# A change to a kernel

A Trainium2 kernel in raw Bass. Each change is traced through the code before it is run; then its result is given, and at the end why.

## The kernel

This version passes the check below. Parts that the changes do not touch are left out, as marked.

~~~python
import concourse.bass as bass
from concourse import mybir
from contextlib import ExitStack
fp32 = mybir.dt.float32
fp32r = mybir.dt.float32r
i32 = mybir.dt.int32
ALU = mybir.AluOpType
ACT = mybir.ActivationFunctionType
LN_EPS = 1e-5
PI = 3.14159265358979
PI_BELOW = 3.1415925
TWO_PI = (6.28125, 1.9350051879882812e-3, 3.0199159819388e-7)
ROUND = 12582912.0
def conditioned_residual_stack(
    nc: bass.Bass,
    xT: bass.AP,
    subject: bass.AP,
    category: bass.AP,
    language: bass.AP,
    delta_t: bass.AP,
    W0T: bass.AP,
    b0: bass.AP,
# ... lines 23 to 33 left out
):
    B, P, C, N = xT.shape
    S, D = b0.shape
    K = b2.shape[0]
    L, A = b1T.shape[1], b1T.shape[0]
    XB, WB, BB, X3B, OB = 4, 3, 2, 4, 3
    LAST = B - 1
    WD = C * D
    PERIOD, AHEAD = 12, 4
    ctx = ExitStack()
    with ctx:
        def sb(name, shape, dt=fp32):
            return ctx.enter_context(nc.sbuf_tensor(name, shape, dt))
        def pb(name, shape):
            return ctx.enter_context(nc.psum_tensor(name, shape, fp32))
        def sem(name):
            return ctx.enter_context(nc.semaphore(name))
        wup_sb = sb("wup_sb", [A, L * D])
        bup_sb = sb("bup_sb", [P, L * D])
        gamma_sb = sb("gamma_sb", [P, L * D])
        beta_sb = sb("beta_sb", [P, L * D])
        b1_sb = sb("b1_sb", [A, L])
        ident = sb("ident", [P, P])
        signed_swap = sb("signed_swap", [N, N])
        ids = sb("ids", [1, 6 * B], i32)
        cos1 = sb("cos1", [N, B])
        sin1 = sb("sin1", [N, B])
        eps = sb("eps", [N, 1])
# ... lines 62 to 71 left out
        w2_hi = sb("w2_hi", [P, WD], fp32r)
        w2_lo = sb("w2_lo", [P, WD], fp32r)
        b2_in = [sb(f"b2_in{i}", [P, D]) for i in range(BB)]
        w1_in = [sb(f"w1_in{i}", [P, C * A]) for i in range(2)]
        x1 = sb("x1", [N, D])
        mix = sb("mix", [N, N])
        x2T_hi = sb("x2T_hi", [P, C * N], fp32r)
        x2T_lo = sb("x2T_lo", [P, C * N], fp32r)
        x3 = [sb(f"x3_{i}", [N, D]) for i in range(X3B)]
        x3b = [sb(f"x3b{i}", [N, D]) for i in range(2)]
        x3T = sb("x3T", [P, C * N])
        hT = sb("hT", [A, N])
        yb = [sb(f"yb{i}", [N, D]) for i in range(OB)]
        stats = sb("stats", [N, 6])
        mean_var = sb("mean_var", [N, 2])
        var_eps = sb("var_eps", [N, 1])
        rstd = sb("rstd", [N, 1])
        ps_l0 = pb("ps_l0", [N, D])
        ps_mix = pb("ps_mix", [P, C * N])
        ps_l2 = pb("ps_l2", [N, D])
        ps_x3T = pb("ps_x3T", [P, C * N])
        ps_y = [pb(f"ps_y{i}", [N, D]) for i in range(2)]
        ps_hT = pb("ps_hT", [A, N])
        ps_diag = pb("ps_diag", [N, N])
        stats_cols = sb("stats_cols", [P, 16])
        icols = stats_cols[:, 8:12].bitcast(i32)
        cols = stats_cols[:, 0:5]
        dt_col = stats_cols[:, 5:6]
        key_col, rank, earlier = (stats_cols[:, n:n + 1] for n in (12, 13, 14))
        irows = x3[0][:, 0:2 * B].bitcast(i32)
        place_row = x3[0][:, 2 * B:3 * B]
        subject_row = x3[0][:, 3 * B:4 * B]
        key_row = x3T[:, 0:B]
        compared = x3T[:, B:2 * B]
        same = x3T[:, 2 * B:3 * B]
        onehot = hT[:, :]
        reached = mix[:, :]
        F = N // 2
        amp_row, freq_row, sin_of, cos_of = (x3[1][:, n * N:(n + 1) * N] for n in range(4))
        ang, turns, angle_sin, angle_cos = (x1[:, n * F:(n + 1) * F] for n in range(4))
        power, sine, cosine = (x3[2][:, n * F:(n + 1) * F] for n in range(3))
        subjects_loaded = sem("subjects_loaded")
        small_loaded = sem("small_loaded")
        bup_loaded = sem("bup_loaded")
        wup_loaded = sem("wup_loaded")
        b1_loaded = sem("b1_loaded")
        beta_loaded = sem("beta_loaded")
        gamma_loaded = sem("gamma_loaded")
        w0_loaded = sem("w0_loaded")
        x_loaded = [sem(f"x_loaded{i}") for i in range(XB)]
        w2_loaded = [sem(f"w2_loaded{i}") for i in range(WB)]
        b2_loaded = [sem(f"b2_loaded{i}") for i in range(BB)]
        w1_loaded = [sem(f"w1_loaded{i}") for i in range(2)]
        out_stored = [sem(f"out_stored{i}") for i in range(OB)]
        zeroed = sem("zeroed")
        consts_made = sem("consts_made")
# ... lines 128 to 130 left out
        ids_made = sem("ids_made")
# ... lines 132 to 153 left out
        mix_made = sem("mix_made")
        x2T_hi_made = sem("x2T_hi_made")
        x2T_lo_made = sem("x2T_lo_made")
        w2_folded = sem("w2_folded")
        w2_hi_made = sem("w2_hi_made")
        w2_lo_made = sem("w2_lo_made")
        x3_made = sem("x3_made")
        x3T_made = sem("x3T_made")
        hT_made = sem("hT_made")
        x3bias_made = sem("x3bias_made")
        x3beta_made = sem("x3beta_made")
        y_made = sem("y_made")
        stats_made = sem("stats_made")
        mean_made = sem("mean_made")
        var_eps_made = sem("var_eps_made")
        rstd_made = sem("rstd_made")
        scaled_made = sem("scaled_made")
        out_made = sem("out_made")
        block = ctx.enter_context(nc.Block())
        def sample_of(eng, s):
            return eng.value_load(ids[0:1, bass.ds(s, 1)], min_val=0, max_val=B - 1)
        def subject_of(eng, s):
            return eng.value_load(ids[0:1, bass.ds(B + s, 1)], min_val=0, max_val=S - 1)
        def category_of(eng, s):
            return eng.value_load(ids[0:1, bass.ds(2 * B + s, 1)], min_val=0, max_val=K - 1)
        def language_of(eng, s):
            return eng.value_load(ids[0:1, bass.ds(3 * B + s, 1)], min_val=0, max_val=L - 1)
        def is_first(eng, s):
            return eng.value_load(ids[0:1, bass.ds(4 * B + s, 1)], min_val=0, max_val=1)
        def ordinal_of(eng, s):
            return eng.value_load(ids[0:1, bass.ds(5 * B + s, 1)], min_val=1, max_val=S)
        def diagonal_of(tile):
            return bass.AP(tile[:, :].tensor, 0, [[WD, P], [D + P, C], [1, P]])
        def landed(s, n):
            return 16 * (s // n + 1)
        halves = (slice(0, WD // 2), slice(WD // 2, WD))
        @block.sync
        def _(sp):
            sp.dma_start(irows[:, B:2 * B], subject.partition_broadcast(P)).then_inc(subjects_loaded, 16)
            for n, ids_dram in ((2, category), (3, language)):
                sp.dma_start(icols[:, n:n + 1], ids_dram.rearrange("a b -> b a")).then_inc(small_loaded, 16)
            sp.sem_inc(w0_lo_made, 2)
            sp.sem_inc(b0_made, 1)
            def loads_of(j, s, n):
                return (s - j) * (16 // n) + 16 * (j // n) + 16
            def fetch_w0(sub):
                sp.dma_start(w0_in[:, :], W0T[bass.ds(sub, 1)].rearrange("o p c d -> p (o c d)")).then_inc(w0_loaded, 16)
                sp.dma_start(b0_in[:, :], b0[bass.ds(sub, 1)].rearrange("o d -> (o d)").partition_broadcast(P))\
                    .then_inc(w0_loaded, 16)
            def load_w0(s):
                first, sub, ordinal = is_first(sp, s), subject_of(sp, s), ordinal_of(sp, s)
                with sp.If(first):
                    sp.wait_ge(w0_lo_made, 2 * ordinal)
                    sp.wait_ge(b0_made, ordinal)
                    fetch_w0(sub)
            def load_x(s, k, j):
                if k >= XB:
                    sp.wait_ge(x_lo_made, s - XB + 1)
                sp.dma_start(x_in[j % XB][:, :], xT[bass.ds(sample_of(sp, s), 1)].rearrange("o p c n -> p (o c n)"))\
                    .then_inc(x_loaded[j % XB], 16)
            def load_w2(s, k, j):
                cat = category_of(sp, s) if k > 0 else sp.value_load(icols[0:1, 2:3], min_val=0, max_val=K - 1)
                if k >= WB:
                    sp.wait_ge(w2_lo_made, 2 * s - 2 * WB + 2)
                sp.dma_start(w2_in[j % WB][:, :], W2[bass.ds(cat, 1)].rearrange("o p c d -> p (o c d)"))\
                    .then_inc(w2_loaded[j % WB], 16)
            def load_b2(s, k, j):
                cat = category_of(sp, s) if k > 0 else sp.value_load(icols[0:1, 2:3], min_val=0, max_val=K - 1)
                if k >= BB:
                    sp.wait_ge(x3_made, s - BB + 1)
                sp.dma_start(b2_in[j % BB][:, :], b2[bass.ds(cat, 1)].rearrange("o d -> (o d)").partition_broadcast(P))\
                    .then_inc(b2_loaded[j % BB], 16)
            def load_w1(s, k, j):
                lang = language_of(sp, s) if k > 0 else sp.value_load(icols[0:1, 3:4], min_val=0, max_val=L - 1)
                if k >= 2:
                    sp.wait_ge(hT_done, s - 1)
                sp.dma_start(w1_in[j % 2][:, :], W1[:, bass.ds(lang, 1)].rearrange("p o c a -> p (o c a)"))\
                    .then_inc(w1_loaded[j % 2], 16)
            def store_out(s, j):
                sample = sample_of(sp, s)
                sp.wait_ge(out_made, s + 1)
                sp.dma_start(out[bass.ds(sample, 1)].rearrange("o n d -> n (o d)"), yb[j % OB][:, :])\
                    .then_inc(out_stored[j % OB], 16)
            sp.dma_start(x_in[0][:, :], xT[0:1].rearrange("o p c n -> p (o c n)")).then_inc(x_loaded[0], 16)
            sp.wait_ge(subjects_loaded, 16)
            fetch_w0(sp.value_load(irows[0:1, B:B + 1], min_val=0, max_val=S - 1))
            sp.wait_ge(small_loaded, 16 * 6)
            load_w2(0, 0, 0)
            load_b2(0, 0, 0)
            load_w1(0, 0, 0)
            sp.wait_ge(ids_made, 2)
            load_x(1, 1, 1)
            load_w2(1, 1, 1)
            load_b2(1, 1, 1)
            load_w1(1, 1, 1)
            load_x(2, 2, 2)
            load_w0(1)
            load_w2(2, 2, 2)
            load_x(3, 3, 3)
            load_w0(2)
            load_w0(3)
            def step(s, k, j):
                if k < LAST - 2:
                    load_w2(s + 3, k + 3, j + 3)
                if k < LAST - 1:
                    load_b2(s + 2, k + 2, j + 2)
                if k >= 2:
                    store_out(s - 2, j - 2)
                if k < LAST - 3:
                    load_x(s + 4, k + 4, j + 4)
                    load_w0(s + 4)
                if k < LAST - 1:
                    load_w1(s + 2, k + 2, j + 2)
# ... lines 267 to 278 left out
        def _(pool):
            pool.iota(icols[:, 0:1], pattern=[[0, 1]], base=0, channel_multiplier=1).then_inc(places_made, 1)
            pool.iota(irows[:, 0:B], pattern=[[1, B]], base=0, channel_multiplier=0).then_inc(places_made, 1)
            pool.memset(ident[:, :], 0.0).then_inc(zeroed, 1)
            pool.memset(signed_swap[:, :], 0.0).then_inc(zeroed, 1)
            pool.memset(minus_half[:, :], -0.5).then_inc(zeroed, 1)
            pool.memset(eps[:, :], LN_EPS).then_inc(zeroed, 1)
            pool.wait_ge(zeroed, 4)
            pool.affine_select(out=ident[:, :], in_=ident[:, :], compare_op=ALU.not_equal, fill=1.0,
                               base=0, pattern=[[-1, P]], channel_multiplier=1).then_inc(consts_made, 1)
            pairs = signed_swap[:, :].rearrange("p (f e) -> p e f", e=2)
            pool.affine_select(out=pairs[:, 1], in_=pairs[:, 1], compare_op=ALU.not_equal, fill=1.0,
                               base=0, pattern=[[-2, N // 2]], channel_multiplier=1).then_inc(consts_made, 1)
            pool.affine_select(out=pairs[:, 0], in_=pairs[:, 0], compare_op=ALU.not_equal, fill=-1.0,
                               base=-1, pattern=[[-2, N // 2]], channel_multiplier=1).then_inc(consts_made, 1)
            pool.wait_ge(consts_made, 3)
            def powers(places):
                n = places.stop - places.start
                pool.tensor_tensor(power[:, places], amp_row[:, 2 * places.start:2 * places.stop:2],
                                   dt_col.broadcast_to([P, n]), ALU.pow).then_inc(power_made, 1)
            def fold_w0(s):
                if s == 0:
                    pool.wait_ge(w0_loaded, 32)
                    pool.tensor_tensor(diagonal_of(w0_in), diagonal_of(w0_in),
                                       ident[:, :].unsqueeze(1).broadcast_to([P, C, P]), ALU.add).then_inc(w0_folded, 1)
                    return
                first = is_first(pool, s)
                with pool.If(first):
                    ordinal = ordinal_of(pool, s)
                    pool.wait_ge(w0_loaded, 32 * ordinal)
                    pool.tensor_tensor(diagonal_of(w0_in), diagonal_of(w0_in),
                                       ident[:, :].unsqueeze(1).broadcast_to([P, C, P]), ALU.add).then_inc(w0_folded, 1)
            def fold_w2(s):
                pool.wait_ge(w2_loaded[s % WB], landed(s, WB))
                pool.tensor_tensor(diagonal_of(w2_in[s % WB]), diagonal_of(w2_in[s % WB]),
                                   ident[:, :].unsqueeze(1).broadcast_to([P, C, P]), ALU.add).then_inc(w2_folded, 1)
            def rest_of_x(s):
                pool.wait_ge(x_hi_made, s + 1)
                pool.tensor_tensor(x_lo[s % 2][:, :], x_in[s % XB][:, :], x_hi[s % 2][:, :].bitcast(fp32),
                                   ALU.subtract).then_inc(x_lo_made, 1)
            def inverse_deviation(s):
                pool.wait_ge(mean_made, s + 1)
                pool.tensor_tensor(var_eps[:, :], mean_var[:, 1:2], eps[:, :], ALU.add).then_inc(var_eps_made, 1)
                if s >= 1:
                    pool.wait_ge(out_made, s)
                pool.wait_ge(var_eps_made, s + 1)
                pool.tensor_tensor(rstd[:, :], var_eps[:, :], minus_half[:, :], ALU.pow).then_inc(rstd_made, 1)
            def add_up_bias(s, lang):
                pool.wait_ge(x3_made, s + 1)
                if s >= 2:
                    pool.wait_ge(y_made, s - 1)
                pool.tensor_tensor(x3b[s % 2][:, :], x3[s % X3B][:, :], bup_sb[:, bass.ds(lang * D, D)], ALU.add)\
                    .then_inc(x3bias_made, 1)
            def add_beta(s, lang):
                pool.wait_ge(x3T_done, s + 1)
                pool.wait_ge(x3bias_made, s + 1)
                pool.tensor_tensor(x3[s % X3B][:, :], x3[s % X3B][:, :], beta_sb[:, bass.ds(lang * D, D)], ALU.add)\
                    .then_inc(x3beta_made, 1)
            pool.wait_ge(small_loaded, 16 * 6)
            powers(slice(0, F // 2))
            rest_of_x(0)
            fold_w0(0)
            powers(slice(F // 2, F))
            fold_w2(0)
            pool.wait_ge(ids_made, 2)
            rest_of_x(1)
            fold_w2(1)
            fold_w0(1)
            fold_w0(2)
            pool.wait_ge(bup_loaded, 16)
            lang = None
            for s in range(B):
                if s >= 2:
                    inverse_deviation(s - 2)
                if s < LAST - 1:
                    pool.wait_ge(w2_lo_made, 2 * s + 2)
                    rest_of_x(s + 2)
                    fold_w2(s + 2)
                lang_before, lang = lang, language_of(pool, s)
                add_up_bias(s, lang)
                if s == 1:
                    pool.wait_ge(beta_loaded, 16)
                if s >= 1:
                    add_beta(s - 1, lang_before)
                if s < LAST - 2:
                    fold_w0(s + 3)
            add_beta(LAST, lang)
            inverse_deviation(LAST - 1)
            inverse_deviation(LAST)
        @block.scalar
        def _(act):
            act.dma_start(dt_col, delta_t.rearrange("a b -> b a")).then_inc(small_loaded, 16)
            act.dma_start(amp_row, amp_tok.rearrange("n o -> (n o)").partition_broadcast(P)).then_inc(small_loaded, 16)
            act.dma_start(freq_row, freq_tok.rearrange("n o -> (n o)").partition_broadcast(P)).then_inc(small_loaded, 16)
            act.dma_start(icols[:, 1:2], subject.rearrange("a b -> b a")).then_inc(small_loaded, 16)
            act.dma_start(b1_sb[:, :], b1T).then_inc(b1_loaded, 16)
            def table(rows_dram):
                return rows_dram.rearrange("l d -> (l d)").partition_broadcast(P)
            def make_diag(s):
                if s >= 1:
                    act.wait_ge(mix_made, s)
                act.activation(ps_diag[:, :], ident[:, :], ACT.Copy, scale=cos1[:, s:s + 1]).then_inc(diag_made, 1)
            def round_x(s):
                if s >= 2:
                    act.wait_ge(l0_done, s - 1)
                act.wait_ge(x_loaded[s % XB], landed(s, XB))
                act.activation(x_hi[s % 2][:, :], x_in[s % XB][:, :], ACT.Copy).then_inc(x_hi_made, 1)
            def convert_w0():
                for n, half in enumerate(halves):
                    act.activation(w0_hi[:, half], w0_in[:, half], ACT.Copy).then_inc(w0_hi_made[n], 1)
                act.activation(b0_sb[:, :], b0_in[:, :], ACT.Copy).then_inc(b0_made, 1)
            def round_w0(s):
                if s == 0:
                    act.wait_ge(w0_folded, 1)
                    convert_w0()
                    return
                first = is_first(act, s)
                with act.If(first):
                    ordinal = ordinal_of(act, s)
                    act.wait_ge(w0_folded, ordinal)
                    act.wait_ge(l0_done, s)
                    act.wait_ge(x1_made, s)
                    convert_w0()
            def round_w2(s, n):
                if n == 0:
                    act.wait_ge(w2_folded, s + 1)
                    if s >= 1:
                        act.wait_ge(w2_lo_made, 2 * s)
                        act.wait_ge(l2_hi_done, s)
                act.activation(w2_hi[:, halves[n]], w2_in[s % WB][:, halves[n]], ACT.Copy).then_inc(w2_hi_made, 1)
            def round_x2T(s):
                if s >= 1:
                    act.wait_ge(l2_done, s)
                act.wait_ge(mix_done, s + 1)
                act.activation(x2T_hi[:, :], ps_mix[:, :], ACT.Copy).then_inc(x2T_hi_made, 1)
            def relu_hT(s, lang):
                if s >= 1:
                    act.wait_ge(up_done, s)
                act.wait_ge(hT_done, s + 1)
                act.activation(hT[:, :], ps_hT[:, :], ACT.Relu, bias=b1_sb[:, bass.ds(lang, 1)]).then_inc(hT_made, 1)
            def copy_x3T(s):
                if s >= 1:
                    act.wait_ge(hT_done, s)
                act.wait_ge(x3T_done, s + 1)
                act.activation(x3T[:, :], ps_x3T[:, :], ACT.Copy).then_inc(x3T_made, 1)
            round_x(0)
            act.wait_ge(w0_loaded, 32)
            act.dma_start(bup_sb[:, :], table(bup)).then_inc(bup_loaded, 16)
            act.dma_start(wup_sb[:, :], Wup.rearrange("p l d -> p (l d)")).then_inc(wup_loaded, 16)
            round_w0(0)
            act.dma_start(beta_sb[:, :], table(beta)).then_inc(beta_loaded, 16)
            act.dma_start(gamma_sb[:, :], table(gamma)).then_inc(gamma_loaded, 16)
            act.wait_ge(angles_reduced, 1)
            act.activation(sine, angle_sin, ACT.Sin).then_inc(trig_made, 1)
            act.wait_ge(angles_reduced, 2)
            act.activation(cosine, angle_cos, ACT.Sin).then_inc(trig_made, 1)
            act.wait_ge(coef_sorted, 1)
            act.activation(sin1[:, :], ps_mix[:, 0:B], ACT.Copy).then_inc(coef_made, 1)
            act.wait_ge(coef_made, 2)
            act.wait_ge(consts_made, 3)
            make_diag(0)
            round_w2(0, 0)
            round_w2(0, 1)
            round_x(1)
            round_x2T(0)
            round_w0(1)
            make_diag(1)
            act.wait_ge(b1_loaded, 16)
            for s in range(B):
                if s >= 1:
                    relu_hT(s - 1, language_of(act, s - 1))
                if s < LAST - 1:
                    round_x(s + 2)
                    make_diag(s + 2)
                if s < LAST:
                    round_w2(s + 1, 0)
                    round_w2(s + 1, 1)
                if s < LAST - 1:
                    round_w0(s + 2)
                copy_x3T(s)
                if s < LAST:
                    round_x2T(s + 1)
            relu_hT(LAST, language_of(act, LAST))
        @block.vector
        def _(dve):
            chain = [0]
            def link(ins):
                chain[0] += 1
                ins.then_inc(chained, 1)
                dve.wait_ge(chained, chain[0])
            dve.wait_ge(subjects_loaded, 16)
            dve.wait_ge(small_loaded, 16 * 6)
            dve.wait_ge(places_made, 2)
            link(dve.tensor_copy(cols[:, 0:4], icols[:, :]))
            link(dve.tensor_copy(place_row, irows[:, 0:B]))
            link(dve.tensor_copy(subject_row, irows[:, B:2 * B]))
# ... lines 475 to 485 left out
            link(dve.tensor_reduce(rank, compared, mybir.AxisListType.X, ALU.add))
            dve.tensor_scalar(onehot, place_row, rank, None, ALU.is_equal).then_inc(onehot_made, 1)
            dve.tensor_scalar(reached, place_row, rank, None, ALU.is_ge).then_inc(onehot_made, 1)
            link(dve.tensor_scalar(compared, place_row, cols[:, 0:1], None, ALU.is_lt))
            link(dve.tensor_scalar(same, subject_row, cols[:, 1:2], None, ALU.is_equal))
            link(dve.tensor_tensor(same, same, compared, ALU.mult))
            link(dve.tensor_reduce(earlier, same, mybir.AxisListType.X, ALU.add))
            dve.tensor_scalar(cols[:, 4:5], earlier, 0.0, None, ALU.is_equal).then_inc(onehot_made, 1)
            link(dve.tensor_scalar(ang, freq_row[:, ::2], dt_col, None, ALU.mult))
            for red, shift in ((angle_sin, 0.0), (angle_cos, 0.25)):
                link(dve.tensor_scalar(turns, ang, 0.5 / PI, shift, ALU.mult, ALU.add))
                link(dve.tensor_scalar(turns, turns, ROUND, None, ALU.add))
                link(dve.tensor_scalar(turns, turns, ROUND, None, ALU.subtract))
                link(dve.scalar_tensor_tensor(out=red, in0=turns, scalar=-TWO_PI[0], in1=ang,
                                              op0=ALU.mult, op1=ALU.add))
                for part in TWO_PI[1:]:
                    link(dve.scalar_tensor_tensor(out=red, in0=turns, scalar=-part, in1=red,
                                                  op0=ALU.mult, op1=ALU.add))
                link(dve.tensor_scalar(red, red, shift * 2 * PI, None, ALU.add))
                dve.tensor_scalar(red, red, PI_BELOW, -PI_BELOW, ALU.min, ALU.max).then_inc(angles_reduced, 1)
            dve.wait_ge(sorted_done, 1)
            dve.tensor_copy(ids[:, 0:4 * B], ps_x3T[0:1, :]).then_inc(ids_made, 1)
            dve.tensor_copy(ids[:, 4 * B:6 * B], ps_l2[0:1, 0:2 * B]).then_inc(ids_made, 1)
            dve.wait_ge(consts_made, 3)
            def coefficients():
                dve.wait_ge(power_made, 2)
                dve.wait_ge(trig_made, 2)
                for wide, trig in ((sin_of, sine), (cos_of, cosine)):
                    dve.tensor_tensor(wide.rearrange("p (f e) -> p f e", e=2),
                                      power.unsqueeze(2).broadcast_to([P, F, 2]),
                                      trig.unsqueeze(2).broadcast_to([P, F, 2]), ALU.mult).then_inc(coef_wide, 1)
            def make_mix(s):
                if s >= 1:
                    dve.wait_ge(mix_done, s)
                dve.wait_ge(diag_made, s + 1)
                dve.scalar_tensor_tensor(out=mix[:, :], in0=signed_swap[:, :], scalar=sin1[:, s:s + 1],
                                         in1=ps_diag[:, :], op0=ALU.mult, op1=ALU.add).then_inc(mix_made, 1)
            def split_w0(n, ordinal):
                half = halves[n]
                dve.wait_ge(w0_hi_made[n], ordinal)
                dve.tensor_tensor(w0_lo[:, half], w0_in[:, half], w0_hi[:, half].bitcast(fp32),
                                  ALU.subtract).then_inc(w0_lo_made, 1)
            def rest_of_w0(s, first):
                with dve.If(first):
                    ordinal = ordinal_of(dve, s)
                    dve.wait_ge(l0_done, s)
                    split_w0(0, ordinal)
                    split_w0(1, ordinal)
            def rest_of_w2(s, n):
                half = halves[n]
                if s >= 1 and n == 0:
                    dve.wait_ge(l2_done, s)
                dve.wait_ge(w2_hi_made, 2 * s + n + 1)
                dve.tensor_tensor(w2_lo[:, half], w2_in[s % WB][:, half], w2_hi[:, half].bitcast(fp32),
                                  ALU.subtract).then_inc(w2_lo_made, 1)
            def finish_l0(s):
                if s >= 1:
                    dve.wait_ge(mix_done, s)
                dve.wait_ge(l0_done, s + 1)
                dve.tensor_tensor(x1[:, :], ps_l0[:, :], b0_sb[:, :], ALU.add).then_inc(x1_made, 1)
            def rest_of_x2T(s):
                if s >= 1:
                    dve.wait_ge(l2_done, s)
                dve.wait_ge(x2T_hi_made, s + 1)
                dve.tensor_tensor(x2T_lo[:, :], ps_mix[:, :], x2T_hi[:, :].bitcast(fp32), ALU.subtract)\
                    .then_inc(x2T_lo_made, 1)
            def finish_l2(s):
                dve.wait_ge(b2_loaded[s % BB], landed(s, BB))
                dve.wait_ge(l2_done, s + 1)
                dve.tensor_tensor(x3[s % X3B][:, :], ps_l2[:, :], b2_in[s % BB][:, :], ALU.add).then_inc(x3_made, 1)
            def statistics(s):
                y = ps_y[s % 2]
                dve.wait_ge(x3bias_made, s + 1)
                dve.wait_ge(up_done, s + 1)
                dve.tensor_tensor(y[:, :], y[:, :], x3b[s % 2][:, :], ALU.add).then_inc(y_made, 1)
                dve.wait_ge(y_made, s + 1)
                dve.bn_stats(stats[:, :], y[:, :]).then_inc(stats_made, 1)
                dve.wait_ge(stats_made, s + 1)
                dve.bn_aggr(mean_var[:, :], stats[:, :]).then_inc(mean_made, 1)
            def centre(s):
                lang = language_of(dve, s)
                y = ps_y[s % 2]
                dve.wait_ge(mean_made, s + 1)
                dve.scalar_tensor_tensor(out=y[:, :], in0=y[:, :], scalar=mean_var[:, 0:1],
                                         in1=gamma_sb[:, bass.ds(lang * D, D)],
                                         op0=ALU.subtract, op1=ALU.mult).then_inc(scaled_made, 1)
            def finish_norm(s):
                if s >= OB:
                    dve.wait_ge(out_stored[s % OB], landed(s, OB) - 16)
                dve.wait_ge(x3beta_made, s + 1)
                dve.wait_ge(scaled_made, s + 1)
                dve.wait_ge(rstd_made, s + 1)
                dve.scalar_tensor_tensor(out=yb[s % OB][:, :], in0=ps_y[s % 2][:, :], scalar=rstd[:, 0:1],
                                         in1=x3[s % X3B][:, :], op0=ALU.mult, op1=ALU.add).then_inc(out_made, 1)
            split_w0(0, 1)
            coefficients()
            split_w0(1, 1)
            dve.wait_ge(coef_sorted, 1)
            dve.tensor_scalar(cos1[:, :], ps_hT[:, :], 1.0, None, ALU.add).then_inc(coef_made, 1)
            dve.wait_ge(coef_made, 2)
            make_mix(0)
# ... lines 587 to 608 left out
            centre(LAST - 1)
            finish_norm(LAST - 1)
            statistics(LAST)
            centre(LAST)
            finish_norm(LAST)
        @block.tensor
        def _(pe):
            pe.wait_ge(onehot_made, 3)
            for n in range(4):
                pe.matmul(ps_x3T[0:1, n * B:(n + 1) * B], cols[:, n:n + 1], onehot, start=True, stop=True)
            pe.matmul(ps_l2[0:1, 0:B], cols[:, 4:5], onehot, start=True, stop=True)
            pe.matmul(ps_l2[0:1, B:2 * B], cols[:, 4:5], reached, start=True, stop=True).then_inc(sorted_done, 1)
            def sort_coefficients():
                pe.wait_ge(coef_wide, 2)
                pe.matmul(ps_mix[:, 0:B], sin_of, onehot, start=True, stop=True)
                pe.matmul(ps_hT[:, :], cos_of, onehot, start=True, stop=True).then_inc(coef_sorted, 1)
            def l0_front(s):
                if s == 0:
                    pe.wait_ge(w0_hi_made[0], 1)
                    pe.wait_ge(w0_hi_made[1], 1)
                if s == 1:
                    pe.wait_ge(diag_made, 2)
                if s >= 1:
                    pe.wait_ge(x1_made, s)
                pe.wait_ge(x_hi_made, s + 1)
                for c in range(C):
                    pe.matmul(ps_l0[:, :], x_hi[s % 2][:, c * N:(c + 1) * N], w0_hi[:, c * D:(c + 1) * D],
                              start=(c == 0), stop=False)
                pe.wait_ge(x_lo_made, s + 1)
                for c in range(C // 2):
                    pe.matmul(ps_l0[:, :], x_lo[s % 2][:, c * N:(c + 1) * N], w0_hi[:, c * D:(c + 1) * D],
                              start=False, stop=False)
            def l0_back(s):
                for c in range(C // 2, C):
                    pe.matmul(ps_l0[:, :], x_lo[s % 2][:, c * N:(c + 1) * N], w0_hi[:, c * D:(c + 1) * D],
                              start=False, stop=False)
                if s == 0:
                    pe.wait_ge(b0_made, 2)
                    pe.wait_ge(w0_lo_made, 4)
                for c in range(C):
                    mm = pe.matmul(ps_l0[:, :], x_hi[s % 2][:, c * N:(c + 1) * N], w0_lo[:, c * D:(c + 1) * D],
                                   start=False, stop=(c == C - 1))
                mm.then_inc(l0_done, 1)
            def rotate(s):
                if s >= 1:
                    pe.wait_ge(x2T_lo_made, s)
                pe.wait_ge(mix_made, s + 1)
                pe.wait_ge(x1_made, s + 1)
                for c in range(C):
                    mm = pe.matmul(ps_mix[:, c * N:(c + 1) * N], x1[:, c * P:(c + 1) * P], mix[:, :],
                                   start=True, stop=True)
                mm.then_inc(mix_done, 1)
            def l2(s):
                if s >= 1:
                    pe.wait_ge(x3_made, s)
                pe.wait_ge(w2_hi_made, 2 * s + 2)
                pe.wait_ge(x2T_hi_made, s + 1)
# ... lines 666 to 669 left out
                for c in range(C):
                    mm = pe.matmul(ps_l2[:, :], x2T_lo[:, c * N:(c + 1) * N], w2_hi[:, c * D:(c + 1) * D],
                                   start=False, stop=False)
                mm.then_inc(l2_hi_done, 1)
                for c in range(C):
                    if c in (0, C // 2):
                        pe.wait_ge(w2_lo_made, 2 * s + 1 + c // (C // 2))
                    mm = pe.matmul(ps_l2[:, :], x2T_hi[:, c * N:(c + 1) * N], w2_lo[:, c * D:(c + 1) * D],
                                   start=False, stop=(c == C - 1))
                mm.then_inc(l2_done, 1)
            def transpose_x3(s):
                if s >= 1:
                    pe.wait_ge(x3T_made, s)
                pe.wait_ge(x3_made, s + 1)
                for c in range(C):
                    mm = pe.transpose(ps_x3T[:, c * N:(c + 1) * N], x3[s % X3B][:, c * P:(c + 1) * P], ident[:, :])
                mm.then_inc(x3T_done, 1)
            def down(s):
                pe.wait_ge(w1_loaded[s % 2], landed(s, 2))
                if s >= 1:
                    pe.wait_ge(hT_made, s)
                pe.wait_ge(x3T_made, s + 1)
                for c in range(C):
                    mm = pe.matmul(ps_hT[:, :], w1_in[s % 2][:, c * A:(c + 1) * A], x3T[:, c * N:(c + 1) * N],
                                   start=(c == 0), stop=(c == C - 1))
                mm.then_inc(hT_done, 1)
            def up(s, lang):
                if s >= 2:
                    pe.wait_ge(out_made, s - 1)
                pe.wait_ge(hT_made, s + 1)
                pe.matmul(ps_y[s % 2][:, :], hT[:, :], wup_sb[:, bass.ds(lang * D, D)], start=True, stop=True)\
                    .then_inc(up_done, 1)
            l0_front(0)
            sort_coefficients()
            l0_back(0)
            pe.wait_ge(coef_made, 2)
            rotate(0)
            pe.wait_ge(ids_made, 2)
            for s in range(B):
                lang_before = language_of(pe, s - 1) if s >= 1 else None
                if s < LAST:
                    l0_front(s + 1)
                l2(s)
                if s < LAST:
                    l0_back(s + 1)
                transpose_x3(s)
# ... lines 716 to 723 left out
def kernel(**inputs):
# ... lines 725 to 730 left out
    B, N, D = x.shape
    P = 128
    C = D // P
    def feature_major(w):
        n, _, cols = w.shape
        return w.reshape(n, C, P, cols).transpose(0, 2, 1, 3)
# ... lines 737 to 758 left out
    for name in arrays:
        arrays[name] = _np.ascontiguousarray(arrays[name])
        args.append(nc.dram_tensor(name, arrays[name].shape, _mybir.dt.from_np(arrays[name].dtype),
                                   kind="ExternalInput").ap())
    args.append(nc.dram_tensor("out", (B, N, D), fp32, kind="ExternalOutput").ap())
# ... lines 764 to 767 left out
~~~

## The check

Each version is built for the chip and then run in the instruction-level simulator with its race detector on. The run must end, and the outputs must be finite and agree with the reference within bounds. A version can fail by a data race, a semaphore race, a deadlock, NaN or inf, wrong values, a read of memory that it has not written, or a refusal by the build. The simulator fills memory that was never written with NaN and refuses most reads of bytes that still belong to an earlier tile.

## Change 1, to the kernel above

~~~diff
--- before.py
+++ after.py
@@ -49,7 +49,7 @@
         def sem(name):
             return ctx.enter_context(nc.semaphore(name))
         wup_sb = sb("wup_sb", [A, L * D])
-        bup_sb = sb("bup_sb", [P, L * D])
+        minus_bup = sb("minus_bup", [P, C * L])
         gamma_sb = sb("gamma_sb", [P, L * D])
         beta_sb = sb("beta_sb", [P, L * D])
         b1_sb = sb("b1_sb", [A, L])
@@ -78,7 +78,6 @@
         x2T_hi = sb("x2T_hi", [P, C * N], fp32r)
         x2T_lo = sb("x2T_lo", [P, C * N], fp32r)
         x3 = [sb(f"x3_{i}", [N, D]) for i in range(X3B)]
-        x3b = [sb(f"x3b{i}", [N, D]) for i in range(2)]
         x3T = sb("x3T", [P, C * N])
         hT = sb("hT", [A, N])
         yb = [sb(f"yb{i}", [N, D]) for i in range(OB)]
@@ -110,9 +109,23 @@
         amp_row, freq_row, sin_of, cos_of = (x3[1][:, n * N:(n + 1) * N] for n in range(4))
         ang, turns, angle_sin, angle_cos = (x1[:, n * F:(n + 1) * F] for n in range(4))
         power, sine, cosine = (x3[2][:, n * F:(n + 1) * F] for n in range(3))
+        bias_rows = nc.dram_tensor("bias_rows", [B, D], fp32, kind="Internal").ap()
+        beta_rows = nc.dram_tensor("beta_rows", [L, D], fp32, kind="Internal").ap()
+        id_rows = yb[0][:, 0:2 * B].bitcast(i32)
+        category_onehot, language_onehot = (yb[0][:, n * B:(n + 1) * B] for n in (2, 3))
+        b2_rows, bup_rows, beta_in = yb[1], yb[2], x3[X3B - 1]
+        bias_sum = b2_in[1]
         subjects_loaded = sem("subjects_loaded")
         small_loaded = sem("small_loaded")
-        bup_loaded = sem("bup_loaded")
+        rows_loaded = sem("rows_loaded")
+        rows_made = sem("rows_made")
+        bup_turned = sem("bup_turned")
+        minus_bup_made = sem("minus_bup_made")
+        bias_summed = sem("bias_summed")
+        bias_copied = sem("bias_copied")
+        bias_stored = sem("bias_stored")
+        beta_made = sem("beta_made")
+        beta_stored = sem("beta_stored")
         wup_loaded = sem("wup_loaded")
         b1_loaded = sem("b1_loaded")
         beta_loaded = sem("beta_loaded")
@@ -160,7 +173,6 @@
         x3_made = sem("x3_made")
         x3T_made = sem("x3T_made")
         hT_made = sem("hT_made")
-        x3bias_made = sem("x3bias_made")
         x3beta_made = sem("x3beta_made")
         y_made = sem("y_made")
         stats_made = sem("stats_made")
@@ -218,10 +230,11 @@
                 sp.dma_start(w2_in[j % WB][:, :], W2[bass.ds(cat, 1)].rearrange("o p c d -> p (o c d)"))\
                     .then_inc(w2_loaded[j % WB], 16)
             def load_b2(s, k, j):
-                cat = category_of(sp, s) if k > 0 else sp.value_load(icols[0:1, 2:3], min_val=0, max_val=K - 1)
+                sample = sample_of(sp, s) if k > 0 else 0
                 if k >= BB:
                     sp.wait_ge(x3_made, s - BB + 1)
-                sp.dma_start(b2_in[j % BB][:, :], b2[bass.ds(cat, 1)].rearrange("o d -> (o d)").partition_broadcast(P))\
+                sp.dma_start(b2_in[j % BB][:, :],
+                             bias_rows[bass.ds(sample, 1)].rearrange("o d -> (o d)").partition_broadcast(P))\
                     .then_inc(b2_loaded[j % BB], 16)
             def load_w1(s, k, j):
                 lang = language_of(sp, s) if k > 0 else sp.value_load(icols[0:1, 3:4], min_val=0, max_val=L - 1)
@@ -234,18 +247,28 @@
                 sp.wait_ge(out_made, s + 1)
                 sp.dma_start(out[bass.ds(sample, 1)].rearrange("o n d -> n (o d)"), yb[j % OB][:, :])\
                     .then_inc(out_stored[j % OB], 16)
+            sp.dma_start(id_rows[:, 0:B], category.partition_broadcast(P)).then_inc(rows_loaded, 16)
+            sp.dma_start(id_rows[:, B:2 * B], language.partition_broadcast(P)).then_inc(rows_loaded, 16)
+            sp.dma_start(b2_rows[0:K, :], b2).then_inc(rows_loaded, 16)
+            sp.dma_start(bup_rows[0:L, :], bup).then_inc(rows_loaded, 16)
+            sp.dma_start(beta_in[0:L, :], beta).then_inc(rows_loaded, 16)
             sp.dma_start(x_in[0][:, :], xT[0:1].rearrange("o p c n -> p (o c n)")).then_inc(x_loaded[0], 16)
             sp.wait_ge(subjects_loaded, 16)
             fetch_w0(sp.value_load(irows[0:1, B:B + 1], min_val=0, max_val=S - 1))
             sp.wait_ge(small_loaded, 16 * 6)
             load_w2(0, 0, 0)
-            load_b2(0, 0, 0)
             load_w1(0, 0, 0)
+            sp.wait_ge(beta_made, 1)
+            sp.dma_start(beta_rows, beta_in[0:L, :]).then_inc(beta_stored, 16)
             sp.wait_ge(ids_made, 2)
             load_x(1, 1, 1)
             load_w2(1, 1, 1)
+            sp.wait_ge(bias_copied, 1)
+            sp.dma_start(bias_rows, bias_sum[:, :]).then_inc(bias_stored, 16)
+            load_w1(1, 1, 1)
+            sp.wait_ge(bias_stored, 16)
+            load_b2(0, 0, 0)
             load_b2(1, 1, 1)
-            load_w1(1, 1, 1)
             load_x(2, 2, 2)
             load_w0(1)
             load_w2(2, 2, 2)
@@ -323,19 +346,15 @@
                     pool.wait_ge(out_made, s)
                 pool.wait_ge(var_eps_made, s + 1)
                 pool.tensor_tensor(rstd[:, :], var_eps[:, :], minus_half[:, :], ALU.pow).then_inc(rstd_made, 1)
-            def add_up_bias(s, lang):
-                pool.wait_ge(x3_made, s + 1)
-                if s >= 2:
-                    pool.wait_ge(y_made, s - 1)
-                pool.tensor_tensor(x3b[s % 2][:, :], x3[s % X3B][:, :], bup_sb[:, bass.ds(lang * D, D)], ALU.add)\
-                    .then_inc(x3bias_made, 1)
             def add_beta(s, lang):
                 pool.wait_ge(x3T_done, s + 1)
-                pool.wait_ge(x3bias_made, s + 1)
+                pool.wait_ge(y_made, s + 1)
                 pool.tensor_tensor(x3[s % X3B][:, :], x3[s % X3B][:, :], beta_sb[:, bass.ds(lang * D, D)], ALU.add)\
                     .then_inc(x3beta_made, 1)
             pool.wait_ge(small_loaded, 16 * 6)
             powers(slice(0, F // 2))
+            pool.wait_ge(rows_loaded, 16 * 5)
+            pool.tensor_tensor(beta_in[0:L, :], beta_in[0:L, :], bup_rows[0:L, :], ALU.subtract).then_inc(beta_made, 1)
             rest_of_x(0)
             fold_w0(0)
             powers(slice(F // 2, F))
@@ -345,8 +364,6 @@
             fold_w2(1)
             fold_w0(1)
             fold_w0(2)
-            pool.wait_ge(bup_loaded, 16)
-            lang = None
             for s in range(B):
                 if s >= 2:
                     inverse_deviation(s - 2)
@@ -354,16 +371,14 @@
                     pool.wait_ge(w2_lo_made, 2 * s + 2)
                     rest_of_x(s + 2)
                     fold_w2(s + 2)
-                lang_before, lang = lang, language_of(pool, s)
-                add_up_bias(s, lang)
                 if s == 1:
                     pool.wait_ge(beta_loaded, 16)
                 if s >= 1:
-                    add_beta(s - 1, lang_before)
+                    add_beta(s - 1, language_of(pool, s - 1))
                 if s < LAST - 2:
                     fold_w0(s + 3)
-            add_beta(LAST, lang)
             inverse_deviation(LAST - 1)
+            add_beta(LAST, language_of(pool, LAST))
             inverse_deviation(LAST)
         @block.scalar
         def _(act):
@@ -416,22 +431,28 @@
                     act.wait_ge(up_done, s)
                 act.wait_ge(hT_done, s + 1)
                 act.activation(hT[:, :], ps_hT[:, :], ACT.Relu, bias=b1_sb[:, bass.ds(lang, 1)]).then_inc(hT_made, 1)
-            def copy_x3T(s):
+            def copy_x3T(s, lang):
                 if s >= 1:
                     act.wait_ge(hT_done, s)
                 act.wait_ge(x3T_done, s + 1)
-                act.activation(x3T[:, :], ps_x3T[:, :], ACT.Copy).then_inc(x3T_made, 1)
+                for c in range(C):
+                    act.activation(x3T[:, c * N:(c + 1) * N], ps_x3T[:, c * N:(c + 1) * N], ACT.Identity,
+                                   bias=minus_bup[:, bass.ds(lang + c * L, 1)]).then_inc(x3T_made, 1)
             round_x(0)
             act.wait_ge(w0_loaded, 32)
-            act.dma_start(bup_sb[:, :], table(bup)).then_inc(bup_loaded, 16)
             act.dma_start(wup_sb[:, :], Wup.rearrange("p l d -> p (l d)")).then_inc(wup_loaded, 16)
             round_w0(0)
-            act.dma_start(beta_sb[:, :], table(beta)).then_inc(beta_loaded, 16)
+            act.wait_ge(beta_stored, 16)
+            act.dma_start(beta_sb[:, :], table(beta_rows)).then_inc(beta_loaded, 16)
             act.dma_start(gamma_sb[:, :], table(gamma)).then_inc(gamma_loaded, 16)
             act.wait_ge(angles_reduced, 1)
             act.activation(sine, angle_sin, ACT.Sin).then_inc(trig_made, 1)
             act.wait_ge(angles_reduced, 2)
             act.activation(cosine, angle_cos, ACT.Sin).then_inc(trig_made, 1)
+            act.wait_ge(bup_turned, 1)
+            act.activation(minus_bup[:, :], ps_y[0][:, 0:C * L], ACT.Copy, scale=-1.0).then_inc(minus_bup_made, 1)
+            act.wait_ge(bias_summed, 1)
+            act.activation(bias_sum[:, :], ps_y[1][:, :], ACT.Copy).then_inc(bias_copied, 1)
             act.wait_ge(coef_sorted, 1)
             act.activation(sin1[:, :], ps_mix[:, 0:B], ACT.Copy).then_inc(coef_made, 1)
             act.wait_ge(coef_made, 2)
@@ -444,9 +465,13 @@
             round_w0(1)
             make_diag(1)
             act.wait_ge(b1_loaded, 16)
+            act.wait_ge(minus_bup_made, 1)
+            act.wait_ge(ids_made, 2)
+            lang = None
             for s in range(B):
-                if s >= 1:
-                    relu_hT(s - 1, language_of(act, s - 1))
+                lang_before, lang = lang, language_of(act, s)
+                if s >= 1:
+                    relu_hT(s - 1, lang_before)
                 if s < LAST - 1:
                     round_x(s + 2)
                     make_diag(s + 2)
@@ -455,10 +480,10 @@
                     round_w2(s + 1, 1)
                 if s < LAST - 1:
                     round_w0(s + 2)
-                copy_x3T(s)
+                copy_x3T(s, lang)
                 if s < LAST:
                     round_x2T(s + 1)
-            relu_hT(LAST, language_of(act, LAST))
+            relu_hT(LAST, lang)
         @block.vector
         def _(dve):
             chain = [0]
@@ -503,6 +528,11 @@
                                                   op0=ALU.mult, op1=ALU.add))
                 link(dve.tensor_scalar(red, red, shift * 2 * PI, None, ALU.add))
                 dve.tensor_scalar(red, red, PI_BELOW, -PI_BELOW, ALU.min, ALU.max).then_inc(angles_reduced, 1)
+            dve.wait_ge(rows_loaded, 16 * 5)
+            link(dve.tensor_copy(category_onehot, id_rows[:, 0:B]))
+            link(dve.tensor_copy(language_onehot, id_rows[:, B:2 * B]))
+            dve.tensor_scalar(category_onehot, category_onehot, cols[:, 0:1], None, ALU.is_equal).then_inc(rows_made, 1)
+            dve.tensor_scalar(language_onehot, language_onehot, cols[:, 0:1], None, ALU.is_equal).then_inc(rows_made, 1)
             dve.wait_ge(sorted_done, 1)
             dve.tensor_copy(ids[:, 0:4 * B], ps_x3T[0:1, :]).then_inc(ids_made, 1)
             dve.tensor_copy(ids[:, 4 * B:6 * B], ps_l2[0:1, 0:2 * B]).then_inc(ids_made, 1)
@@ -555,9 +585,8 @@
                 dve.tensor_tensor(x3[s % X3B][:, :], ps_l2[:, :], b2_in[s % BB][:, :], ALU.add).then_inc(x3_made, 1)
             def statistics(s):
                 y = ps_y[s % 2]
-                dve.wait_ge(x3bias_made, s + 1)
                 dve.wait_ge(up_done, s + 1)
-                dve.tensor_tensor(y[:, :], y[:, :], x3b[s % 2][:, :], ALU.add).then_inc(y_made, 1)
+                dve.tensor_tensor(y[:, :], y[:, :], x3[s % X3B][:, :], ALU.add).then_inc(y_made, 1)
                 dve.wait_ge(y_made, s + 1)
                 dve.bn_stats(stats[:, :], y[:, :]).then_inc(stats_made, 1)
                 dve.wait_ge(stats_made, s + 1)
@@ -618,6 +647,16 @@
                 pe.matmul(ps_x3T[0:1, n * B:(n + 1) * B], cols[:, n:n + 1], onehot, start=True, stop=True)
             pe.matmul(ps_l2[0:1, 0:B], cols[:, 4:5], onehot, start=True, stop=True)
             pe.matmul(ps_l2[0:1, B:2 * B], cols[:, 4:5], reached, start=True, stop=True).then_inc(sorted_done, 1)
+            pe.wait_ge(rows_loaded, 16 * 5)
+            pe.wait_ge(consts_made, 3)
+            for c in range(C):
+                mm = pe.transpose(ps_y[0][:, c * L:(c + 1) * L], bup_rows[0:L, c * P:(c + 1) * P], ident[0:L, 0:L])
+            mm.then_inc(bup_turned, 1)
+            def sum_biases():
+                pe.wait_ge(rows_made, 2)
+                pe.matmul(ps_y[1][:, :], category_onehot[0:K, :], b2_rows[0:K, :], start=True, stop=False)
+                pe.matmul(ps_y[1][:, :], language_onehot[0:L, :], bup_rows[0:L, :], start=False, stop=True)\
+                    .then_inc(bias_summed, 1)
             def sort_coefficients():
                 pe.wait_ge(coef_wide, 2)
                 pe.matmul(ps_mix[:, 0:B], sin_of, onehot, start=True, stop=True)
@@ -679,7 +718,7 @@
                 mm.then_inc(l2_done, 1)
             def transpose_x3(s):
                 if s >= 1:
-                    pe.wait_ge(x3T_made, s)
+                    pe.wait_ge(x3T_made, C * s)
                 pe.wait_ge(x3_made, s + 1)
                 for c in range(C):
                     mm = pe.transpose(ps_x3T[:, c * N:(c + 1) * N], x3[s % X3B][:, c * P:(c + 1) * P], ident[:, :])
@@ -688,8 +727,8 @@
                 pe.wait_ge(w1_loaded[s % 2], landed(s, 2))
                 if s >= 1:
                     pe.wait_ge(hT_made, s)
-                pe.wait_ge(x3T_made, s + 1)
                 for c in range(C):
+                    pe.wait_ge(x3T_made, C * s + c + 1)
                     mm = pe.matmul(ps_hT[:, :], w1_in[s % 2][:, c * A:(c + 1) * A], x3T[:, c * N:(c + 1) * N],
                                    start=(c == 0), stop=(c == C - 1))
                 mm.then_inc(hT_done, 1)
@@ -700,6 +739,7 @@
                 pe.matmul(ps_y[s % 2][:, :], hT[:, :], wup_sb[:, bass.ds(lang * D, D)], start=True, stop=True)\
                     .then_inc(up_done, 1)
             l0_front(0)
+            sum_biases()
             sort_coefficients()
             l0_back(0)
             pe.wait_ge(coef_made, 2)
~~~

### Trace

1. Hunks in order.
- `bup_sb` [P, L*D] goes and `minus_bup` [P, C*L] comes. `x3b` goes.
- DRAM `bias_rows` [B, D] and `beta_rows` [L, D] come. Aliases come on `yb[0]` (id rows, two one-hots), `yb[1]`, `yb[2]`, `x3[3]` and `b2_in[1]`.
- Nine semaphores come; `bup_loaded` and `x3bias_made` go.
- SP: `load_b2` reads `bias_rows` by sample, five row loads are added, there are two stores, and `load_b2(0)` is later.
- Pool: `add_up_bias` goes, `add_beta` waits `y_made`, `beta_made` comes, and the tail is reordered.
- ACT: `copy_x3T` becomes C activations with a bias, plus `minus_bup`, the `bias_sum` copy, a `beta_stored` wait, and `lang` carried.
- DVE: one-hots are built, and `statistics` reads `x3`.
- PE: bup transposes into `ps_y[0]`, `sum_biases` into `ps_y[1]`, and `x3T_made` counts by C.

2. Sizes. `onehot = hT[:, :]` [A, N] is compared from `place_row` [P, B], and `ids[:, 0:4 * B]` takes all columns of row 0 of `ps_x3T` [P, C*N]. So A = P = 128, B = N = 128 and C = 4, with D = 512 and LAST = 127. K and L are not printed; K and L must be at most 128. L tables of 2 KiB in SBUF keep L small. K is bounded by no printed line.

3. Algebra. Now x3' = l2 + b2 + bup, so y = up + x3' equals the old y. The transposed copy adds `minus_bup` at column `lang + c*L`. That column holds -bup[lang, c*128+p], since transpose c fills `c*L:(c+1)*L`, and the highest column is 4L-1, inside C*L. The output adds x3' + (beta - bup) = x3 + beta. The values agree up to fp32 rounding.

4. Does `bias_rows` have the right index? `category_onehot[k, j]` is category[j] == k, as `cols[:, 0:1]` is the iota down partitions. The matmul gives [B, D] in original sample order, and `load_b2` uses `sample_of`. For k = 0 it uses 0, matching `x_in[0]` from `xT[0:1]`. Two matmuls, `start=True` then `start=False`, cover the same columns and accumulate as the Trainium skill's PSUM page describes for `first_mm`.

5. First writers. `rows_loaded` gets 5 x 16 = 80; DVE, Pool and PE each wait for 80, the full total, so no partial count misleads. `small_loaded` still has 2 SP + 4 ACT loads = 96. The one-hot copies are linked before the in-place `is_equal`. Columns 0:256 hold ids and 256:512 the one-hots: disjoint. `rows_made` 2 precedes `sum_biases`. `ident` is guarded by `consts_made` 3.

6. DRAM round trips. `beta_made` 1, the SP store, `beta_stored` 16 on ACT, then `table(beta_rows)`. `bias_copied` 1, the SP store, an SP wait on `bias_stored` 16, then `load_b2(0)` and `load_b2(1)`. The second overwrites `b2_in[1]`, whose store has finished by then. Queue order alone would not be enough, but both paths wait for completion.

7. Reuse of aliases. When does `finish_l2(3)` overwrite `x3[3]`, which the beta store reads? ACT waits `beta_stored` before both Sin activations, and DVE waits `trig_made` 2 in `coefficients`, so the store is complete. `yb[2]` is read by Pool (finished at `beta_made`, which SP waits before the b2 load that DVE needs) and by PE before `up(0)`. `yb[0]` and `yb[1]` are read by `sum_biases`, whose `bias_summed` precedes the bias path. `finish_norm(0)` comes after all of these.

8. PSUM. `ps_y[0]` is read by ACT for `minus_bup` and `ps_y[1]` for `bias_sum`; each is 2 KiB, its own bank. PE may write `ps_y[1]` while ACT reads `ps_y[0]`: different banks. `up(0)` and `up(1)` wait `hT_made`, from later ACT instructions in a strict FIFO. The total remains eight tensors. ACT may read and write as asked; Pool touches only SBUF.

9. Prologue deadlock? Pool reaches `beta_made` needing only `small_loaded` and `rows_loaded`. SP then stores and waits `ids_made`; DVE supplies it after PE's `sorted_done`, which needs only `onehot_made`. ACT waits `bup_turned` (PE, before `l0_front(0)`), then `bias_summed`. That needs `l0_front(0)`: `w0_hi_made` is earlier on ACT, and `x_lo_made` 1 is from Pool after `x_hi_made`. `sort_coefficients` needs `coef_wide`, from DVE with `power_made` 2 and `trig_made` 2, all upstream. No cycle.

10. `x3T_made`. For s = 0 PE waits 1, 2, 3, 4; for s = 1, `transpose_x3` waits 4 and `down` waits 5..8; for s = 127, 509..512. ACT adds four each time. ACT starts s only after `hT_done` s, so `x3T` is not overwritten under `down`. Each chunk's wait covers its columns.

11. DVE same-engine read: `statistics(s)` reads `x3[s % 4]` written by `finish_l2(s)`. Is that ordered by a semaphore? It waits `up_done` s+1; PE's `transpose_x3(s)` waited `x3_made` s+1, and `up(s)` follows it through `down` and `hT_made`. That carries completion, so the removed `x3bias_made` wait left no gap.

12. `add_beta(s)` writes `x3` after `x3T_done` and `y_made` s+1, so both readers are finished. Pool's removed `x3_made` wait is implied by `y_made`.

13. Steady-state deadlock? Pool trip s now waits `y_made` s before `fold_w0(s + 3)`. `y_made` s needs `up(s-1)` and hence `relu_hT(s-1)` at the start of ACT trip s. Before it ACT has done at most `round_w0(s+1)`, folded in Pool trip s-2. `mean_made` s was already waited at the next trip's start, so only `fold_w0(s+3)` moved behind it. The DVE loop is left out (lines 587 to 608). The printed tail `centre(LAST - 1)` puts `statistics(s-1)` after `finish_norm(s-2)` in trip s, which fits: `x3beta_made` s-1 comes from Pool trip s-1, needing `statistics(s-2)`.

14. Tail. `add_beta(127)` waits `y_made` 128, reached only after `finish_norm(126)`, which needs `rstd_made` 127. The moved `inverse_deviation(LAST - 1)` supplies that first. `finish_norm(126)` also needs `x3beta_made` 127, made in Pool trip 127. The last `inverse_deviation(127)` waits `out_made` 127, available. The old order would have hung; the new one does not.

15. ACT's `ids` reads in the loop follow `ids_made` 2, and its own `minus_bup` read follows `minus_bup_made` 1. `lang` is reloaded each trip, `lang_before` serving `relu_hT(s-1)`. Dynamic bias slices already exist for `b1_sb`. SBUF shrinks by about L*2 KiB + 4 KiB per partition.

16. Weighing: no fault was found. The riskiest new access is DVE's `x3` read in `statistics`, closed by `dve.wait_ge(up_done, s + 1)`; the riskiest order is the Pool tail, closed by the swapped `inverse_deviation(LAST - 1)`. Doubt remains in the omitted DVE loop and in K. The forecast is a pass.

Verdict before the run: it passes the check (chance of passing: 84 in 100).

### Result

The version passed the check. It also gave the right result on a Trainium2 chip.

## Why change 1 passed

A near version deadlocked:

~~~text
DeadlockException: Deadlock detected!
simulate(): machine quiescent with 9 timeline(s) still parked — deadlock:
  Core 0: PL waits for DVE, DVE waits for PL.
  The program has branches, so an instruction said to be still to come may never run.
  Core 0: PL is stuck at I-39755 (FusedRegOps, just before kernel.py:352): y_made (Sem169) is 127 and must be >= 128. DVE I-29709 (TensorTensor, kernel.py:589) would add 1, but comes 1 instruction after I-29707, where DVE is stuck.
[cut]
~~~

From that version to this one:

~~~diff
--- before.py
+++ after.py
@@ -378,6 +378,6 @@
                 if s < LAST - 2:
                     fold_w0(s + 3)
+            inverse_deviation(LAST - 1)
             add_beta(LAST, language_of(pool, LAST))
-            inverse_deviation(LAST - 1)
             inverse_deviation(LAST)
         @block.scalar
@@ -728,6 +728,6 @@
                 if s >= 1:
                     pe.wait_ge(hT_made, s)
-                pe.wait_ge(x3T_made, C * (s + 1))
                 for c in range(C):
+                    pe.wait_ge(x3T_made, C * s + c + 1)
                     mm = pe.matmul(ps_hT[:, :], w1_in[s % 2][:, c * A:(c + 1) * A], x3T[:, c * N:(c + 1) * N],
                                    start=(c == 0), stop=(c == C - 1))
~~~

The Pool tail is the likeliest place to break. `add_beta` now waits `y_made` s + 1 where it used to wait `x3bias_made`, which Pool itself raised. So `add_beta(LAST, ...)` needs `y_made` 128, from the first add of `statistics(LAST)`. The printed DVE tail runs `finish_norm(LAST - 1)` before that, and it waits `rstd_made` 127. Only Pool's `inverse_deviation(LAST - 1)` raises it to 127. In this version that call stands before `add_beta(LAST, ...)`. Its own waits, `mean_made` 127, `out_made` 126 and `var_eps_made` 127 (raised by its own first instruction), need nothing later from Pool.

The near version had the two calls in the other order. Its message has Pool stuck with `y_made` at 127, needing 128, and DVE's I-29709 still to come behind I-29707, where DVE is stuck waiting for Pool. The printed part of the message does not name the semaphore at I-29707. By the code it is `finish_norm(126)` at its `rstd_made` wait: that is the last DVE work before `statistics(LAST)`, and its other wait on Pool, `x3beta_made` 127, is met by `add_beta(126)` in Pool trip 127.

The original kernel had `add_beta` first too, but its wait was met by Pool's own `add_up_bias`, so no circle through DVE existed. The rule, from the code and the message, is that a wait must not depend on an increment which its own engine issues later. The other differing lines, the per-chunk `x3T_made` waits, reach the same final count and do not bear on the deadlock.

The trace in hindsight. The forecast was right. Step 14 decided it: it follows `y_made` 128 back through `finish_norm(126)` to `rstd_made` 127, and says "The old order would have hung", which the near version's message confirms. The counts recompute: 80 for `rows_loaded`, 96 for `small_loaded`, 509 to 512 for `x3T_made` at s = 127, nine new semaphores. Step 13 rests partly on the left-out DVE loop and infers its order from the printed tail; the pass settles that doubt for the simulator and the right result agrees on the chip. The doubt about K in step 2 is settled too, since the slices over K rows built and ran.

To carry over. When a change replaces a wait on an engine's own earlier increment with a wait on another engine's result, trace the last iterations after the loop: check that nothing that engine issues afterwards is needed to produce that result.
